# Second layer-norm activations turned by fp16 DMA transposes instead of TensorE, with single-buffered softmax weights and a re-staggered engine schedule

A Trainium2 kernel in raw Bass, reviewed for correctness before it was run.

## The reference

~~~python
import numpy as np
import jax
import jax.numpy as jnp
def _softmax(x, axis=-1):
    return jax.nn.softmax(x, axis=axis)
def _gelu(x):
    return jax.nn.gelu(x, approximate=True)
def _silu(x):
    return jax.nn.silu(x)
def _sigmoid(x):
    return jax.nn.sigmoid(x)
def _layernorm(x, axis=-1, eps=1e-05):
    m = jnp.mean(x, axis=axis, keepdims=True)
    v = jnp.var(x, axis=axis, keepdims=True)
    return (x - m) / jnp.sqrt(v + eps)
def _scatter_add(tgt, idx, src, axis=0):
    return tgt.at[idx].add(src)
def _segment_sum(src, seg, n):
    return jax.ops.segment_sum(src, seg, n)
kernel_name = 'mk_gnn_preln_d2_gnn_r8_71c7cb'
def setup_inputs(seed: int=0):
    np.random.seed(seed)
    _w = jnp.asarray
    def _rec_inputs():
        import jax
        import jax.numpy as jnp
        _gk = jax.random.key(seed)
        x = -0.0002928 + 1 * jax.random.normal(jax.random.fold_in(_gk, 1), (1024, 512), jnp.float32)
        src = jax.random.randint(jax.random.fold_in(_gk, 2), (16384,), 0, 1024, jnp.int32)
        dst = jnp.minimum((1024 * jax.random.uniform(jax.random.fold_in(_gk, 3), (16384,)) ** 2.0).astype(jnp.int32), 8191)
        _o = jnp.argsort(dst, stable=True)
        src = src[_o]
        dst = dst[_o]
        return (x, src, dst)
    x, src, dst = _rec_inputs()
    def _L0_gnn_setup():
        import jax, jax.numpy as jnp
        import numpy as np
        NEG = -1000000.0
        key = jax.random.key(seed)
        ks = jax.random.split(key, 8)
        N, D_IN, D_Q, D_K, E = (1024, 512, 512, 512, 32768)
        s = 1.0 / np.sqrt(D_IN)
        return {'x': jax.random.normal(ks[0], (N, D_IN), dtype=jnp.float32), 'edge_index': jax.random.randint(ks[1], (2, E), 0, N, dtype=jnp.int64), 'Wq': jax.random.normal(ks[2], (D_IN, D_Q), dtype=jnp.float32) * s, 'bq': jax.random.normal(ks[3], (D_Q,), dtype=jnp.float32) * 0.01, 'Wk': jax.random.normal(ks[4], (D_IN, D_K), dtype=jnp.float32) * s, 'bk': jax.random.normal(ks[5], (D_K,), dtype=jnp.float32) * 0.01, 'Wv': jax.random.normal(ks[6], (D_IN, D_K), dtype=jnp.float32) * s, 'bv': jax.random.normal(ks[7], (D_K,), dtype=jnp.float32) * 0.01}
    _L0_gnn_all = _L0_gnn_setup()
    _L0_gnn_in = {k: v for k, v in _L0_gnn_all.items() if k in ('Wq', 'bq', 'Wk', 'bk', 'Wv', 'bv')}
    del _L0_gnn_all
    def _L1_gnn_setup():
        import jax, jax.numpy as jnp
        import numpy as np
        N = 1250
        E = 20000
        IN_C = 512
        HID = 512
        OUT_C = 512
        BN_EPS = 1e-05
        key = jax.random.key(seed)
        ks = jax.random.split(key, 8)
        x = jax.random.normal(ks[0], (N, IN_C), dtype=jnp.float32)
        src = jax.random.randint(ks[1], (E,), 0, N)
        off = jax.random.randint(ks[2], (E,), 1, N)
        dst = (src + off) % N
        edge_index = jnp.stack([src, dst]).astype(jnp.int64)
        W1 = jax.random.normal(ks[3], (IN_C, HID), dtype=jnp.float32) * (1.0 / np.sqrt(IN_C))
        b1 = jnp.zeros((HID,), dtype=jnp.float32)
        gamma = jnp.ones((HID,), dtype=jnp.float32)
        beta = jnp.zeros((HID,), dtype=jnp.float32)
        W2 = jax.random.normal(ks[4], (HID, OUT_C), dtype=jnp.float32) * (1.0 / np.sqrt(HID))
        b2 = jnp.zeros((OUT_C,), dtype=jnp.float32)
        return {'x': x, 'W1': W1, 'b1': b1, 'gamma': gamma, 'beta': beta, 'W2': W2, 'b2': b2, 'edge_index': edge_index}
    _L1_gnn_all = _L1_gnn_setup()
    _L1_gnn_in = {k: v for k, v in _L1_gnn_all.items() if k in ('W1', 'b1', 'gamma', 'beta', 'W2', 'b2')}
    del _L1_gnn_all
    return {'x': x, 'src': src, 'dst': dst, 'L0_gnn_Wq': _L0_gnn_in['Wq'], 'L0_gnn_bq': _L0_gnn_in['bq'], 'L0_gnn_Wk': _L0_gnn_in['Wk'], 'L0_gnn_bk': _L0_gnn_in['bk'], 'L0_gnn_Wv': _L0_gnn_in['Wv'], 'L0_gnn_bv': _L0_gnn_in['bv'], 'L1_gnn_W1': _L1_gnn_in['W1'], 'L1_gnn_b1': _L1_gnn_in['b1'], 'L1_gnn_gamma': _L1_gnn_in['gamma'], 'L1_gnn_beta': _L1_gnn_in['beta'], 'L1_gnn_W2': _L1_gnn_in['W2'], 'L1_gnn_b2': _L1_gnn_in['b2']}
def reference(x, src, dst, L0_gnn_Wq, L0_gnn_bq, L0_gnn_Wk, L0_gnn_bk, L0_gnn_Wv, L0_gnn_bv, L1_gnn_W1, L1_gnn_b1, L1_gnn_gamma, L1_gnn_beta, L1_gnn_W2, L1_gnn_b2):
    import jax
    import jax.numpy as jnp
    def _L0_gnn_ref(x, edge_index, Wq, bq, Wk, bk, Wv, bv):
        import jax, jax.numpy as jnp
        import numpy as np
        NEG = -1000000.0
        q = x @ Wq + bq
        k = x @ Wk + bk
        v = x @ Wv + bv
        N = x.shape[0]
        adj = jnp.zeros((N, N), dtype=x.dtype).at[edge_index[0], edge_index[1]].set(1.0)
        a = q @ k.T / jnp.sqrt(jnp.asarray(q.shape[-1], dtype=x.dtype))
        a = a * adj + (1.0 - adj) * NEG
        attn = jax.nn.softmax(a, axis=-1)
        return attn @ v
    def _L1_gnn_ref(x, W1, b1, gamma, beta, W2, b2, edge_index):
        import jax, jax.numpy as jnp
        import numpy as np
        N = 1250
        E = 20000
        IN_C = 512
        HID = 512
        OUT_C = 512
        BN_EPS = 1e-05
        n = x.shape[0]
        loops = jnp.arange(n, dtype=edge_index.dtype)
        src = jnp.concatenate([edge_index[0], loops])
        dst = jnp.concatenate([edge_index[1], loops])
        deg = jax.ops.segment_sum(jnp.ones_like(dst, dtype=x.dtype), dst, num_segments=n)
        dinv = jnp.where(deg > 0, deg ** (-0.5), 0.0)
        w = dinv[src] * dinv[dst]
        def agg(h):
            return jax.ops.segment_sum(w[:, None] * h[dst], src, num_segments=n)
        h = x @ W1 + b1
        h = agg(h)
        mu = jnp.mean(h, axis=0)
        var = jnp.var(h, axis=0)
        h = gamma * (h - mu) * jax.lax.rsqrt(var + BN_EPS) + beta
        h = jax.nn.relu(h)
        h = h @ W2 + b2
        h = agg(h)
        return h
    edge_index = jnp.stack([src, dst])
    h = jnp.maximum(_layernorm(x, axis=-1), 0.0)
    x = x + _L0_gnn_ref(h, edge_index, L0_gnn_Wq, L0_gnn_bq, L0_gnn_Wk, L0_gnn_bk, L0_gnn_Wv, L0_gnn_bv)
    h = jnp.maximum(_layernorm(x, axis=-1), 0.0)
    x = x + _L1_gnn_ref(h, L1_gnn_W1, L1_gnn_b1, L1_gnn_gamma, L1_gnn_beta, L1_gnn_W2, L1_gnn_b2, edge_index)
    return x
_drawn_inputs = setup_inputs
def setup_inputs(seed=0):
    import zlib
    import numpy as np
    out = dict(_drawn_inputs(seed))
    spreads = {'L1_gnn_b1': (0.0, 0.1),
     'L1_gnn_gamma': (1.0, 0.2),
     'L1_gnn_beta': (0.0, 0.1),
     'L1_gnn_b2': (0.0, 0.1)}
    factors = {'L0_gnn_bq': 64.0, 'L0_gnn_bk': 64.0, 'L0_gnn_bv': 6.618}
    for name, (base, spread) in spreads.items():
        noise = np.random.default_rng([zlib.crc32(name.encode()), seed]).standard_normal(out[name].shape)
        drawn = base * np.exp(spread * noise) if base else spread * noise
        out[name] = jnp.asarray(drawn.astype(out[name].dtype))
    for name, factor in factors.items():
        out[name] = (out[name] * factor).astype(out[name].dtype)
    return out
~~~

## The kernel before

This version passed the check below.

Parts that the change does not touch are left out, as marked.

~~~python
from contextlib import ExitStack
import concourse.bass as bass
from concourse import mybir
P = 128
N = 1024
D = 512
E = 16384
NT = N // P
KC = D // P
NCH = E // P
HALF = 512
WIN = 64
NW = N // WIN
UNROLL = 4
RING = 4
ORDER = (14, 15) + tuple(range(14))
ITEM_BANKS = 4
LOADS = 2
XT = 4
ADJ = 2
P_UNIT = 32768.0
EXACT = 4096.0
SCALE = float(D) ** -0.5
NEG = -1.0e6
EPS = 1e-5
ALU = mybir.AluOpType
ACT = mybir.ActivationFunctionType
AX = mybir.AxisListType
F32 = mybir.dt.float32
F32R = mybir.dt.float32r
BF16 = mybir.dt.bfloat16
F16 = mybir.dt.float16
I32 = mybir.dt.int32
I16 = mybir.dt.int16
def gnn_kernel(nc, x, src, dst, Wq, bq, Wk, bk, Wv, bv, W1, b1, gamma, beta, W2, b2, out):
    ctx = ExitStack()
    def sb(name, shape, dt, where=ctx):
        return where.enter_context(nc.sbuf_tensor(name, shape, dt))
    def shared(*groups):
        made = []
        for g in groups:
            s = ExitStack()
            made += [sb(name, shape, dt, s) for name, shape, dt in g]
            s.close()
        return made
    def hold(name, kib):
        sb(name, [P, 256 * kib], F32)
    hT, pT, w2, _, w2_raw, g32 = shared(
        [("hT", [P, 2, KC, N], F32R)],
        [("pT", [P, 2, 2, NT, P], F32R), ("w2", [P, 2, KC, D], F32R)],
        [("pT_place", [P, 2, 2, NT, P], F32R), ("w2_raw", [P, 2, KC, D], F32)],
        [("g32", [P, KC, N], F32)])
    hold("region_hT", 32)
    wA, wA_raw, x1 = shared([("wA", [P, 2, KC, D], F32R)],
                            [("wA_raw", [P, 2, KC, D], F32)],
                            [("x1", [P, NT, D], F32)])
    hold("region_wA", 16)
    wB, wB_raw = shared([("wB", [P, 2, KC, D], F32R)], [("wB_raw", [P, 2, KC, D], F32)])
    hold("region_wB", 16)
    qh, _, src_oh, edge_i, edge_f, chunk1, hit, reach = shared(
        [("qh", [P, NT, 2, KC * P], F32R)],
        [("qh_first_half", [P, NT // 2, 2, KC * P], F32R), ("src_oh", [P, RING, UNROLL, HALF], BF16)],
        [("edge_i", [P, 2, P], I32), ("edge_f", [P, 2, P], F32), ("chunk1", [P, 2, NCH], F32),
         ("hit", [P, 2, NCH], F32), ("reach", [P, 2, NCH], F32)])
    hold("region_qh", 32)
    kT, cnt = shared([("kT", [P, 2, KC, N], F32R)], [("cnt", [P, NT, N], F32R)])
    hold("region_kT", 32)
    v, zT = shared([("v", [P, NT, 2, D], F32R)], [("zT", [P, 2, KC, N], F32R)])
    hold("region_v", 32)
    T = sb("T", [P, 2, N], F32)
    cnt16 = sb("cnt16", [P, NT, NT, P], I16)
    adj = sb("adj", [P, ADJ, N], I16)
    xt = sb("xt", [P, XT, D], F32)
    ht, iota = shared([("ht", [P, D], F32)], [("iota", [P, HALF], F16)])
    hold("region_ht", 2)
# ... lines 76 to 110 left out
    ps = ctx.enter_context(nc.psum_tensor("ps", [P, 8, HALF], F32))
    bank = lambda b: ps[:, b, :]
    sem_names = """
    ident_zeroed ident_ready zeros_ready pad_ready iota_ready tables_ready consts
    dst_in src_in ext_ready ext_ps edge_f_ready ecol_ps ecol_ready drel_ready lim_ready lim_ps bounds_ready
    x_in0 x_in1 x_in2 x_in3 bk_in bcol_in bias_in b1_in
    wA_in0 wA_in1 wB_in0 wB_in1 w2_in0 w2_in1 w00_hi w_hi w_lo wp_lo
    bn1_ready ln_coef h_ready item_ps item_hi item_lo hT_half_used
    onehots onehots_used c_done c16 loops_added adj_in0 adj_in1 adj_in2 adj_in3
    deg_ready degm_ready degm_ps flag_ready dinv_ready
    s_ps mask_set masked top_ready exp_done rinv_ready p16_hi p16_lo p16_hi_in p16_lo_in p_hi p_lo pv_ps xb_ready x1_ready
    bn_ready ln2_coef h2_ready h2T_ps h2T_hi h2T_lo w1_ps h1_tmp h1_hi h1_lo
    cnt_act cnt_dve bc_ps bc_ready agg1_ps g_ready g_stats z_coef z_ready z_hi z_lo
    w2_ps h2b_tmp h2b_hi h2b_lo agg2_ps out_ready out_done0 out_done1 out_done2 out_done3
    res_ready res_used pool_step dve_step
    """.split()
    S = {n: ctx.enter_context(nc.semaphore(n)) for n in sem_names}
    first_items = [("h", t, 0) for t in range(KC)]
    first_keys = [("k", 0, c) for c in range(KC)]
    ahead = [first_keys, [],
             [("v", 0, 0), ("h", 4, 0)], [("v", 1, 0), ("h", 5, 0)], [("v", 2, 0), ("h", 6, 0)], [("v", 3, 0), ("h", 7, 0)],
             [("v", 4, 0)], [("k", 1, 0), ("k", 1, 1)], [("k", 1, 2), ("k", 1, 3)], [("v", 5, 0)], [("v", 6, 0)],
             [("v", 7, 0)], [("q", 0, 0)], [("q", 0, 1)], [("q", 0, 2)], [("q", 0, 3)]]
    items = first_items + sum(ahead, []) + [("q", 1, c) for c in range(KC)]
    nth = lambda item: items.index(item) + 1
    item_bank = lambda item: 2 + item[2] if item in first_keys else 4 + items.index(item) % ITEM_BANKS
    def item_dest(item, part):
        what, n, c = item
        if what == "h":
            return hT[:, part, :, n * P:(n + 1) * P]
        if what == "k":
            return kT[:, part, c, n * HALF:(n + 1) * HALF]
        if what == "q":
            return qh[:, 4 * n:4 * n + 4, part, c * P:(c + 1) * P]
        return v[:, n, part, :]
    def item_ps(item):
        ps_ = bank(item_bank(item))
# ... lines 148 to 158 left out
    ACT_COUNTS, DVE_COUNTS = (0, 1, 2, 3), (4, 5, 6, 7)
    block = ctx.enter_context(nc.Block())
    @block.sync
    def _(sp):
        sp.dma_start(edge_i[:, 0, :], dst.rearrange("(c j) -> c j", j=P)).then_inc(S["dst_in"], 16)
        sp.dma_start(edge_i[:, 1, :], src.rearrange("(c j) -> c j", j=P)).then_inc(S["src_in"], 16)
        def load_x(n):
            if XT <= n < NT + XT:
                sp.wait_ge(S["h_ready"], n - XT + 1)
            if n >= NT + XT:
                sp.wait_ge(S["x1_ready"], n - NT - XT + 1)
            sp.dma_start(xt[:, n % XT, :], x[(n % NT) * P:(n % NT + 1) * P, :]).then_inc(S[f"x_in{n % XT}"], 16)
        def turn_counts(t):
            if t == 0:
                sp.wait_ge(S["c16"], 2 * NW)
            if t >= ADJ:
                sp.wait_ge(S["masked"], t - ADJ + 1)
            sp.dma_start_transpose(adj[:, t % ADJ, :].rearrange("p (b n) -> p b n", b=NT),
                                   cnt16[:, t, :, :].rearrange("p b n -> p (b n)")).then_inc(
                S[f"adj_in{t % ADJ}"], 16)
        def load_w(i):
# ... lines 180 to 183 left out
        for t in range(XT):
            load_x(t)
        load_w(0)
        sp.dma_start(bcol[:, 1, :], bk.rearrange("(c p) -> p c", p=P),
                     allow_slow_non_contiguous=True).then_inc(S["bk_in"], 16)
        load_w(1)
        for i, b in ((0, bq), (2, gamma), (3, beta)):
            sp.dma_start(bcol[:, i, :], b.rearrange("(c p) -> p c", p=P),
                         allow_slow_non_contiguous=True).then_inc(S["bcol_in"], 16)
        for t in range(XT, NT):
            load_x(t)
        sp.dma_start(bias_row[:, 0, :], bv.rearrange("(o n) -> o n", o=1).to_broadcast([P, D])).then_inc(S["bias_in"], 16)
        sp.dma_start(bias_row[:, 1, :], b1.rearrange("(o n) -> o n", o=1).to_broadcast([P, D])).then_inc(S["b1_in"], 16)
        for t in range(XT):
            load_x(NT + t)
        sp.wait_ge(S["item_ps"], nth(("k", 1, KC - 1)))
        load_w(2)
        sp.wait_ge(S["item_ps"], nth(("v", NT - 1, 0)))
        load_w(3)
        def turn_p(t, part, split, done, landed):
            sp.wait_ge(S[split], t + 1)
            if t >= 1:
                sp.wait_ge(S[done], t)
            sp.dma_start_transpose(p16T[:, part, :, :], p16[:, part, :]).then_inc(S[landed], 16)
        for t in range(ADJ):
            turn_counts(t)
        for t in range(NT):
            turn_p(t, 0, "p16_hi", "p_hi", "p16_hi_in")
            turn_p(t, 1, "p16_lo", "p_lo", "p16_lo_in")
            if t == 0:
                sp.wait_ge(S["item_ps"], len(items))
                load_w(4)
            if t + ADJ < NT:
                turn_counts(t + ADJ)
            if XT <= t + 3 < NT:
                load_x(NT + t + 3)
        sp.wait_ge(S["xb_ready"], NT)
        sp.dma_start(bias_row[:, 0, :], b2.rearrange("(o n) -> o n", o=1).to_broadcast([P, D])).then_inc(S["bias_in"], 16)
        for t in range(NT):
            sp.wait_ge(S["out_ready"], t + 1)
            sp.dma_start(out[t * P:(t + 1) * P, :], xt[:, t % XT, :]).then_inc(S[f"out_done{t % XT}"], 16)
        for u in range(XT):
            sp.wait_ge(S[f"out_done{u}"], 16 * NT // XT)
    @block.gpsimd
    def _(pool):
        def pw(out_, in_, w):
            return pool.tensor_tensor(out_, in_, half_pow[:, 0:w], ALU.pow)
        pool.memset(ident[:, :], 0.0).then_inc(S["ident_zeroed"], 1)
        pool.iota(iota_w[:, :, :].rearrange("p (a d) u -> p a d u", a=2), pattern=[[N, 2], [1, WIN], [0, UNROLL]], base=0,
                  channel_multiplier=0, allow_small_or_imprecise_dtypes=True)
# ... lines 234 to 248 left out
        pool.wait_ge(S["ident_ready"], 1)
        pool.tensor_copy(identb[:, :], ident[:, :]).then_inc(S["consts"], 1)
        n_steps = [0]
        def step(ins):
# ... lines 253 to 255 left out
        def ln1(t):
# ... lines 257 to 260 left out
            step(pw(lnc[:, 2, p], lnc[:, 1, p], 2))
            pool.tensor_tensor(lnc[:, 3, p], lnc[:, 0, p], lnc[:, 2, p], ALU.mult).then_inc(S["ln_coef"], 2)
        def split_w(i, loads=range(LOADS)):
            for j in loads:
                pool.wait_ge(S["w_hi"], w_hi_count(i, j))
                pool.tensor_tensor(weight_load(i, j, "lo"), weight_load(i, j, "raw"), weight_load(i, j, "hi").bitcast(F32),
                                   ALU.subtract).then_inc(S["wp_lo"], 1)
        for t in range(0, NT, 2):
            ln1(t)
        pool.wait_ge(S["deg_ready"], 1)
        pw(dinv[:, :], deg[:, :], NT).then_inc(S["dinv_ready"], 1)
        def add_bv(t):
            n = NT + t
            if t == 0:
                pool.wait_ge(S["bias_in"], 16)
            pool.wait_ge(S[f"x_in{n % XT}"], 16 * (n // XT + 1))
            pool.tensor_tensor(xt[:, n % XT, :], xt[:, n % XT, :], bias_row[:, 0, :], ALU.add).then_inc(S["xb_ready"], 1)
        def mask_fill(t):
            if t >= 2:
                pool.wait_ge(S["p16_lo"], t - 1)
            pool.memset(T[:, t % 2, :], NEG / SCALE).then_inc(S["mask_set"], 1)
        def ln2_coef(t):
            pool.wait_ge(S["bn_ready"], t + 1)
            step(pool.tensor_scalar(lnb[:, 0, t:t + 1], bnag[:, t, 1:2], 1.0, EPS, ALU.mult, ALU.add))
            step(pw(lnb[:, 1, t:t + 1], lnb[:, 0, t:t + 1], 1))
            pool.tensor_scalar(lnb[:, 2, t:t + 1], bnag[:, t, 0:1], lnb[:, 1, t:t + 1], -1.0, ALU.mult,
                               ALU.mult).then_inc(S["ln2_coef"], 1)
        mask_fill(0)
        mask_fill(1)
        for t in range(XT):
            add_bv(t)
        split_w(3)
        for t in range(NT):
            ln2_coef(t)
            if t + XT < NT:
                add_bv(t + XT)
            if t + 2 < NT:
                mask_fill(t + 2)
            if 0 <= t - 1 < LOADS:
                split_w(4, (t - 1,))
        for c in range(KC):
            pool.wait_ge(S["g_stats"], c + 1)
            step(pool.tensor_scalar(bnc[:, 0, c:c + 1], bnag[:, c, 1:2], 1.0, EPS, ALU.mult, ALU.add))
            step(pw(bnc[:, 1, c:c + 1], bnc[:, 0, c:c + 1], 1))
            if c == 0:
                pool.wait_ge(S["bcol_in"], 48)
            step(pool.tensor_tensor(bnc[:, 2, c:c + 1], bnc[:, 1, c:c + 1], bcol[:, 2, c:c + 1], ALU.mult))
            step(pool.tensor_tensor(bnc[:, 0, c:c + 1], bnag[:, c, 0:1], bnc[:, 2, c:c + 1], ALU.mult))
            pool.tensor_tensor(bnc[:, 3, c:c + 1], bcol[:, 3, c:c + 1], bnc[:, 0, c:c + 1],
                               ALU.subtract).then_inc(S["z_coef"], 1)
    @block.scalar
    def _(act):
        def split_w(i, loads=range(LOADS)):
            for j in loads:
                act.wait_ge(S[f"{weights[i][3]}{j}"], weights[i][4])
                act.activation(weight_load(i, j, "hi"), weight_load(i, j, "raw"),
                               ACT.Copy).then_inc(S["w_hi"], 1)
        def layer_norm(t):
            act.wait_ge(S["ln_coef"], t + 1)
            if t >= KC:
                act.wait_ge(S["item_ps"], nth(("h", t - KC, 0)))
            act.activation(T[:, (t % KC) // 2, (t % 2) * D:(t % 2 + 1) * D], xt[:, t % XT, :], ACT.Relu,
                           bias=lnc[:, 3, t:t + 1], scale=lnc[:, 2, t:t + 1]).then_inc(S["h_ready"], 1)
        def counts(i):
            w = ORDER[i]
# ... lines 326 to 331 left out
        def hi_of(item):
            what, n, c = item
            act.wait_ge(S["item_ps"], nth(item))
            if what in "kq":
                if item == ("q", 1, 0):
# ... lines 337 to 339 left out
            else:
                act.activation(item_dest(item, 0), item_ps(item), ACT.Copy).then_inc(S["item_hi"], 1)
        for t in range(KC):
            layer_norm(t)
# ... lines 344 to 362 left out
        def softmax_exp(t):
            act.wait_ge(S["top_ready"], t + 1)
            act.activation(T[:, t % 2, :], T[:, t % 2, :], ACT.Exp, bias=smx[:, 1, t:t + 1], scale=SCALE,
                           accum_out=smx[:, 2, t:t + 1]).then_inc(S["exp_done"], 1)
        def p16_hi(t):
            act.wait_ge(S["exp_done"], t + 1)
            if t >= 1:
                act.wait_ge(S["p16_hi_in"], 16 * t)
            act.activation(p16[:, 0, :], T[:, t % 2, :], ACT.Copy, scale=P_UNIT).then_inc(S["p16_hi"], 1)
        def p_hi(t):
            act.wait_ge(S["p16_hi_in"], 16 * (t + 1))
            if t >= 2:
                act.wait_ge(S["pv_ps"], t - 1)
            act.activation(pT[:, t % 2, 0, :, :], p16T[:, 0, :, :], ACT.Copy, scale=1.0 / P_UNIT).then_inc(S["p_hi"], 1)
        def h2_relu(t):
            act.wait_ge(S["ln2_coef"], t + 1)
            if t >= 1:
                act.wait_ge(S["h2T_ps"], t)
            act.activation(ht[:, :], x1[:, t, :], ACT.Relu, bias=lnb[:, 2, t:t + 1],
                           scale=lnb[:, 1, t:t + 1]).then_inc(S["h2_ready"], 1)
        def h2T_hi(t):
            act.wait_ge(S["h2T_ps"], t + 1)
            if t >= 1:
                act.wait_ge(S["w1_ps"], t)
            act.activation(hnT[:, 0, :], bank(7), ACT.Copy).then_inc(S["h2T_hi"], 1)
        def h1_hi(t):
            act.wait_ge(S["h1_tmp"], t + 1)
            act.activation(qh[:, t, 0, :], vb[:, t % 2, :], ACT.Copy, scale=dinv[:, t:t + 1]).then_inc(S["h1_hi"], 1)
        def count_parts(blocks):
            for b in blocks:
                act.activation(cnt[:, b, :].rearrange("p (s n) -> p s n", n=P), cnt16[:, :, b, :], ACT.Copy).then_inc(S["cnt_act"], 1)
        act.wait_ge(S["dinv_ready"], 1)
        for i in range(NT + 2):
            if 2 <= i <= NT:
                p_hi(i - 1)
            if i >= 2:
                h2_relu(i - 2)
                h2T_hi(i - 2)
            if i < NT:
                softmax_exp(i)
            if i == 1:
                act.wait_ge(S["hT_half_used"], 1)
                p_hi(0)
            if i < NT:
                p16_hi(i)
            if i == 0:
                hi_of(("q", 1, 1))
                split_w(3)
            if i == 1:
                hi_of(("q", 1, 2))
                hi_of(("q", 1, 3))
            if i == NT + 1:
                act.wait_ge(S["bc_ps"], 1)
                act.activation(T[:, 1, :], ps[:, 4:6, :].rearrange("p a n -> p (a n)"),
                               ACT.Copy).then_inc(S["bc_ready"], 1)
            if i >= 2:
                h1_hi(i - 2)
            if 0 <= i - 3 < LOADS:
                split_w(4, (i - 3,))
            if i == NT - 1:
                act.wait_ge(S["s_ps"], NT)
                act.wait_ge(S["loops_added"], NT)
                count_parts(ACT_COUNTS)
        for c in range(KC):
            act.wait_ge(S["z_coef"], c + 1)
            act.activation(g32[:, c, :], g32[:, c, :], ACT.Relu, bias=bnc[:, 3, c:c + 1],
                           scale=bnc[:, 2, c:c + 1]).then_inc(S["z_ready"], 1)
            act.wait_ge(S["z_ready"], c + 1)
            act.activation(zT[:, 0, c, :], g32[:, c, :], ACT.Copy).then_inc(S["z_hi"], 1)
        for t in range(NT):
            act.wait_ge(S["h2b_tmp"], t + 1)
            act.activation(qh[:, t, 0, :], vb[:, t % 2, :], ACT.Copy, scale=dinv[:, t:t + 1]).then_inc(S["h2b_hi"], 1)
    @block.vector
    def _(dve):
# ... lines 437 to 446 left out
        dve.wait_ge(S["src_in"], 16)
        step(dve.tensor_scalar(edge_f[:, 1, :], edge_i[:, 1, :], float(HALF), float(N), ALU.is_ge, ALU.mult))
        step(dve.tensor_tensor(edge_f[:, 0, :], edge_f[:, 1, :], edge_i[:, 0, :], ALU.add))
        dve.scalar_tensor_tensor(out=edge_f[:, 1, :], in0=edge_f[:, 1, :], scalar=-0.5, in1=edge_i[:, 1, :], op0=ALU.mult,
                                 op1=ALU.add).then_inc(S["edge_f_ready"], 1)
        def stats(t):
            for u in (t, t + 1):
                dve.wait_ge(S[f"x_in{u % XT}"], 16 * (u // XT + 1))
                ins = dve.bn_stats(bnst1[:, u, :], xt[:, u % XT, :])
            step(ins)
# ... lines 457 to 478 left out
        dve.wait_ge(S["lim_ps"], 1)
        dve.tensor_scalar(lohi[0:1, :], bank(0)[0:1, 0:NW], float(NCH), None, ALU.add).then_inc(S["bounds_ready"], 1)
        dve.wait_ge(S["bounds_ready"], 1)
        dve.wait_ge(S["ecol_ready"], 2)
# ... lines 483 to 486 left out
        def split_w(i, j):
# ... lines 488 to 491 left out
            dve.tensor_tensor(weight_load(i, j, "lo"), weight_load(i, j, "raw"),
                              weight_load(i, j, "hi").bitcast(F32), ALU.subtract).then_inc(S["w_lo"], 1)
        def lo_of(item):
            what, n, c = item
            dve.wait_ge(S["item_hi"], nth(item))
            hi = item_dest(item, 0).bitcast(F32)
            if what in "kq":
                dve.scalar_tensor_tensor(out=item_dest(item, 1), in0=item_ps(item),
                                         scalar=bcol[:, "qk".index(what), c:c + 1], in1=hi, op0=ALU.add,
                                         op1=ALU.subtract).then_inc(S["item_lo"], 1)
            else:
                dve.tensor_tensor(item_dest(item, 1), item_ps(item), hi, ALU.subtract).then_inc(S["item_lo"], 1)
        made = dve.alloc_register("made")
        dve.reg_mov(made, 0)
# ... lines 506 to 563 left out
        def large_flag():
            dve.wait_ge(S["degm_ps"], 1)
            step(dve.tensor_reduce(degm[0:1, 1:2], bank(6)[0:1, 0:P], AX.X, ALU.max))
            step(dve.tensor_scalar(degm[0:1, 2:3], degm[0:1, 1:2], EXACT, None, ALU.is_gt))
            dve.tensor_copy(flag[0:1, 0:1], degm[0:1, 2:3]).then_inc(S["flag_ready"], 1)
        def mask_and_max(t):
# ... lines 570 to 576 left out
            step(dve.tensor_reduce(smx[:, 0, t:t + 1], T[:, t % 2, :], AX.X, ALU.max))
            dve.tensor_scalar(smx[:, 1, t:t + 1], smx[:, 0, t:t + 1], -SCALE, None, ALU.mult).then_inc(S["top_ready"], 1)
        def p16_lo(t):
            dve.wait_ge(S["p16_hi"], t + 1)
            if t >= 1:
                dve.wait_ge(S["p16_lo_in"], 16 * t)
            dve.scalar_tensor_tensor(out=p16[:, 1, :], in0=T[:, t % 2, :], scalar=P_UNIT, in1=p16[:, 0, :], op0=ALU.mult,
                                     op1=ALU.subtract).then_inc(S["p16_lo"], 1)
            dve.wait_ge(S["exp_done"], t + 1)
            dve.reciprocal(smx[:, 3, t:t + 1], smx[:, 2, t:t + 1]).then_inc(S["rinv_ready"], 1)
        def p_lo(t):
            dve.wait_ge(S["p16_lo_in"], 16 * (t + 1))
            if t >= 2:
                dve.wait_ge(S["pv_ps"], t - 1)
            dve.tensor_scalar(pT[:, t % 2, 1, :, :], p16T[:, 1, :, :], 1.0 / P_UNIT, None, ALU.mult).then_inc(S["p_lo"], 1)
        def residual(t):
            n = NT + t
            dve.wait_ge(S["xb_ready"], t + 1)
            dve.wait_ge(S["rinv_ready"], t + 1)
            dve.wait_ge(S["pv_ps"], t + 1)
            dve.scalar_tensor_tensor(out=x1[:, t, :], in0=bank(4), scalar=smx[:, 3, t:t + 1], in1=xt[:, n % XT, :],
                                     op0=ALU.mult, op1=ALU.add).then_inc(S["x1_ready"], 1)
            dve.wait_ge(S["x1_ready"], t + 1)
            step(dve.bn_stats(bnst[:, 0, :], x1[:, t, :]))
            dve.bn_aggr(bnag[:, t, :], bnst[:, 0:1, :]).then_inc(S["bn_ready"], 1)
            dve.wait_ge(S["bn_ready"], t + 1)
        def h2T_lo(t):
            dve.wait_ge(S["h2T_hi"], t + 1)
            dve.tensor_tensor(hnT[:, 1, :], bank(7), hnT[:, 0, :].bitcast(F32), ALU.subtract).then_inc(S["h2T_lo"], 1)
        def h1_tmp(t):
            dve.wait_ge(S["w1_ps"], t + 1)
            dve.tensor_tensor(vb[:, t % 2, :], bank(7), bias_row[:, 1, :], ALU.add).then_inc(S["h1_tmp"], 1)
        def h1_lo(t):
            dve.wait_ge(S["h1_hi"], t + 1)
            dve.scalar_tensor_tensor(out=qh[:, t, 1, :], in0=vb[:, t % 2, :], scalar=dinv[:, t:t + 1],
                                     in1=qh[:, t, 0, :].bitcast(F32), op0=ALU.mult,
                                     op1=ALU.subtract).then_inc(S["h1_lo"], 1)
        dve.wait_ge(S["b1_in"], 16)
        for i in range(NT + 2):
            if 2 <= i <= NT:
                p_lo(i - 1)
            if i >= 2:
                h2T_lo(i - 2)
            if i < NT:
                mask_and_max(i)
                add_loops(i)
            if i == 0:
                large_flag()
            if i == 1:
                dve.wait_ge(S["hT_half_used"], 1)
                p_lo(0)
            if i >= 2:
                h1_tmp(i - 2)
            if i < NT:
                p16_lo(i)
            if i == 0:
                lo_of(("q", 1, 1))
            if i == 1:
                lo_of(("q", 1, 2))
                lo_of(("q", 1, 3))
            if i >= 2:
                h1_lo(i - 2)
            if i == NT - 1:
                dve.wait_ge(S["loops_added"], NT)
                for b in DVE_COUNTS:
                    dve.tensor_copy(cnt[:, b, :].rearrange("p (s n) -> p s n", n=P), cnt16[:, :, b, :]).then_inc(S["cnt_dve"], 1)
            if 1 <= i <= NT:
                residual(i - 1)
        def z_lo(c):
            dve.wait_ge(S["z_hi"], c + 1)
            dve.tensor_tensor(zT[:, 1, c, :], g32[:, c, :], zT[:, 0, c, :].bitcast(F32),
                              ALU.subtract).then_inc(S["z_lo"], 1)
        dve.wait_ge(S["flag_ready"], 1)
        large = dve.value_load(flag[0:1, 0:1], min_val=0, max_val=1)
        def rest_of_counts(g, cols, h_cols=None):
            with dve.If(large > 0):
                with dve.Fori(0, NT) as d:
                    dve.wait_ge(S["res_used"], d + g * NT + 1)
# ... lines 655 to 658 left out
                    dve.tensor_tensor(res[:, 0:w].rearrange("p (s n) -> p s n", n=P),
                                      cnt16[:, cols.start // P:cols.stop // P, bass.ds(d, 1), :].rearrange(
                                          "p s t n -> p (s t) n"),
                                      cnt[:, bass.ds(d, 1), cols].rearrange("p t (s n) -> p (t s) n", n=P).bitcast(F32),
                                      ALU.subtract).then_inc(S["res_ready"], 1)
        dve.wait_ge(S["cnt_act"], len(ACT_COUNTS))
        dve.wait_ge(S["bc_ready"], 1)
        for c in range(KC):
            for n in range(2):
# ... lines 668 to 670 left out
                dve.tensor_tensor(g32[:, c, n * HALF:(n + 1) * HALF], bank(g),
                                  T[:, 1, n * HALF:(n + 1) * HALF], ALU.mult).then_inc(S["g_ready"], 1)
                dve.wait_ge(S["g_ready"], g + 1)
                step(dve.bn_stats(bnst[:, n, :], g32[:, c, n * HALF:(n + 1) * HALF]))
# ... lines 675 to 680 left out
        for t in range(NT + 1):
# ... lines 682 to 686 left out
            if t >= 1:
                u = t - 1
                dve.wait_ge(S["h2b_hi"], u + 1)
                dve.scalar_tensor_tensor(out=qh[:, u, 1, :], in0=vb[:, u % 2, :], scalar=dinv[:, u:u + 1],
                                         in1=qh[:, u, 0, :].bitcast(F32), op0=ALU.mult,
                                         op1=ALU.subtract).then_inc(S["h2b_lo"], 1)
        for t in range(NT):
            rest_of_counts(2 * KC + t, slice(t * P, (t + 1) * P))
            dve.wait_ge(S["agg2_ps"], t + 1)
            if t >= XT:
                dve.wait_ge(S[f"out_done{t % XT}"], 16 * (t // XT))
            dve.scalar_tensor_tensor(out=xt[:, t % XT, :], in0=bank(t), scalar=dinv[:, t:t + 1],
                                     in1=x1[:, t, :], op0=ALU.mult, op1=ALU.add).then_inc(S["out_ready"], 1)
    @block.tensor
    def _(pe):
        def three(out_, stat, mov, first, last):
            pe.matmul(out_, stat(1), mov(0), start=first, stop=False)
            pe.matmul(out_, stat(0), mov(1), start=False, stop=False)
# ... lines 705 to 719 left out
        def make(item):
            what, n, c = item
            i = nth(item)
            if i > ITEM_BANKS:
                pe.wait_ge(S["item_lo"], max(n for n, other in enumerate(items[:i - 1], 1)
                                             if item_bank(other) == item_bank(item)))
            if what == "h":
# ... lines 727 to 731 left out
                return
            pe.wait_ge(S["item_lo"], nth(("h", n if what == "v" else 4 * n + 3, 0)))
            if (n, c) == (0, 0):
                pe.wait_ge(S["w_lo"], LOADS * ("kvq".index(what) + 1))
# ... lines 736 to 768 left out
        pe.wait_ge(S["lim_ready"], 1)
        pe.transpose(bank(0)[:, 0:P], lim[:, 4:5].to_broadcast([P, P]), ident[:, :]).then_inc(S["lim_ps"], 1)
        make(("h", 2, 0))
        make(("h", 3, 0))
        pe.wait_ge(S["bounds_ready"], 1)
        def keys_pass(c, part, other, ks, first=False, last=False):
            for k in ks:
                m = pe.matmul(bank(item_bank(first_keys[c])), wA[:, part, k, c * P:(c + 1) * P], hT[:, other, k, 0:HALF],
# ... lines 777 to 782 left out
        half = KC // LOADS
        pe.wait_ge(S["item_hi"], nth(("h", KC - 1, 0)))
        pe.wait_ge(S["w00_hi"], 1)
        pe.wait_ge(S["ecol_ready"], 2)
        for c in range(KC):
            if c >= 2:
                pe.wait_ge(S["item_lo"], nth(("h", c - 2, 0)))
            keys_pass(c, 0, 0, range(half), first=True)
        pe.wait_ge(S["w_hi"], w_hi_count(0, 1))
        for c in range(KC):
            keys_pass(c, 0, 0, range(half, KC))
        pe.wait_ge(S["item_lo"], nth(("h", KC - 1, 0)))
        for c in range(KC):
            keys_pass(c, 0, 1, range(KC))
# ... lines 797 to 808 left out
        def scores(t):
            if t == 0:
                pe.wait_ge(S["c16"], 2 * NW)
                pe.wait_ge(S["item_lo"], nth(("q", 0, KC - 1)))
            if t == 4:
                pe.wait_ge(S["item_lo"], len(items))
            if t >= 2:
                pe.wait_ge(S["masked"], t - 1)
            for n in range(2):
                for k in range(KC):
                    if (n, k) == (1, KC - 1) and t >= 2:
                        h2_turn(t - 2)
                    m = three(bank(2 * (t % 2) + n), lambda a: qh[:, t, a, k * P:(k + 1) * P],
                              lambda a: kT[:, a, k, n * HALF:(n + 1) * HALF], k == 0, k == KC - 1)
            m.then_inc(S["s_ps"], 1)
        def weighted_v(t):
            pe.wait_ge(S["p_hi"], t + 1)
            pe.wait_ge(S["p_lo"], t + 1)
            if t >= 1:
                pe.wait_ge(S["x1_ready"], t)
            for k in range(NT):
                m = three(bank(4), lambda a: pT[:, t % 2, a, k, :], lambda a: v[:, k, a, :], k == 0, k == NT - 1)
            m.then_inc(S["pv_ps"], 1)
        def h2_turn(t):
            pe.wait_ge(S["h2_ready"], t + 1)
            if t == 0:
                pe.wait_ge(S["item_lo"], nth(("q", 1, 3)))
            if t >= 1:
                pe.wait_ge(S["h1_tmp"], t)
            for k in range(KC):
                m = pe.transpose(bank(7)[:, k * P:(k + 1) * P], ht[:, k * P:(k + 1) * P], ident[:, :])
            m.then_inc(S["h2T_ps"], 1)
        def times_w1(t):
            pe.wait_ge(S["h2T_lo"], t + 1)
            if t == 0:
                pe.wait_ge(S["wp_lo"], LOADS)
            for k in range(KC):
                m = three(bank(7), lambda a: hnT[:, a, k * P:(k + 1) * P], lambda a: wB[:, a, k, :],
                          k == 0, k == KC - 1)
            m.then_inc(S["w1_ps"], 1)
        def rest_of_counts(g, product):
            with pe.If(large > 0):
                with pe.Fori(0, NT) as d:
                    pe.wait_ge(S["res_ready"], d + g * NT + 1)
                    product(1, d)
                    product(0, d).then_inc(S["res_used"], 1)
        def agg1(groups, ds):
            for g in groups:
                c, n = divmod(g, 2)
                for d in ds:
                    if g == 0:
                        pe.wait_ge(S["h1_lo"], d + 1)
                        if d in ACT_COUNTS:
                            pe.wait_ge(S["cnt_act"], ACT_COUNTS.index(d) + 1)
                        else:
                            pe.wait_ge(S["cnt_dve"], DVE_COUNTS.index(d) + 1)
                    for a in (1, 0):
                        last = d == NT - 1 and a == 0
                        if last:
                            rest_of_counts(g, lambda a, d: pe.matmul(bank(g), res_h[:, a, :], res[:, :], start=False,
                                                                     stop=False, skip_group_check=True))
                        m = pe.matmul(bank(g), qh[:, d, a, c * P:(c + 1) * P],
                                      cnt[:, d, n * HALF:(n + 1) * HALF], start=(d == 0 and a == 1), stop=last)
                if NT - 1 in ds:
                    m.then_inc(S["agg1_ps"], 1)
        for i in range(NT):
            scores(i)
            if i == 0:
                pe.wait_ge(S["degm_ready"], 1)
                pe.wait_ge(S["item_lo"], nth(("q", 0, 2)))
                pe.transpose(bank(6)[:, 0:P], degm[:, 0:1].to_broadcast([P, P]), ident[:, :]).then_inc(S["degm_ps"], 1)
                make(("q", 1, 1))
            if i == 1:
                make(("q", 1, 2))
                make(("q", 1, 3))
            if i >= 2:
                times_w1(i - 2)
            if i >= 1:
                weighted_v(i - 1)
        pe.wait_ge(S["flag_ready"], 1)
        large = pe.value_load(flag[0:1, 0:1], min_val=0, max_val=1)
        pe.sem_inc(S["res_used"], 1)
        early = (0, 4, 1, 5, 2, 3)
        pe.wait_ge(S["masked"], NT - 1)
        agg1((0, 1), early)
        h2_turn(NT - 2)
        times_w1(NT - 2)
        weighted_v(NT - 1)
        pe.wait_ge(S["masked"], NT)
        agg1((2, 3), early)
        h2_turn(NT - 1)
        pe.wait_ge(S["dinv_ready"], 1)
        pe.wait_ge(S["p_lo"], NT)
        for b in range(NT):
            m = pe.transpose(ps[:, 4 + b // 4, (b % 4) * P:(b % 4 + 1) * P], dinv[:, b:b + 1].to_broadcast([P, P]), ident[:, :])
        m.then_inc(S["bc_ps"], 1)
        agg1((0, 1, 2, 3), range(NT - 2, NT - 1))
        times_w1(NT - 1)
        pe.wait_ge(S["bc_ready"], 1)
        agg1((4, 5), range(0, NT - 1))
        agg1((0, 1, 2, 3, 4, 5), range(NT - 1, NT))
        pe.wait_ge(S["h1_tmp"], NT)
        agg1((6, 7), range(0, NT))
        def times_w2(t, ks):
            if 0 in ks:
                pe.wait_ge(S["g_ready"], t + 1)
            for k in ks:
                m = three(bank(t), lambda a: zT[:, a, k, t * P:(t + 1) * P], lambda a: w2[:, a, k, :],
                          k == 0, k == KC - 1)
            if KC - 1 in ks:
# ... lines 919 to 951 left out
_INS = ["x", "src", "dst", "L0_gnn_Wq", "L0_gnn_bq", "L0_gnn_Wk", "L0_gnn_bk", "L0_gnn_Wv", "L0_gnn_bv",
        "L1_gnn_W1", "L1_gnn_b1", "L1_gnn_gamma", "L1_gnn_beta", "L1_gnn_W2", "L1_gnn_b2"]
def kernel(**inputs):
# ... lines 955 to 959 left out
    for name in _INS:
        a = np.ascontiguousarray(inputs[name])
        arrays[name + "_in"] = a
        args.append(nc.dram_tensor(name + "_in", a.shape, mybir.dt.from_np(a.dtype), kind="ExternalInput").ap())
    args.append(nc.dram_tensor("out_0", (N, D), F32, kind="ExternalOutput").ap())
# ... lines 965 to 968 left out
~~~

## The change

The change takes the transposes of the second layer norm's output off TensorE. ScalarE and VectorE split `ht`, scaled by `H_UNIT`, into an fp16 high part and an fp16 remainder. The sync queue turns both parts with DMA transposes, and the two engines scale them back into `hnT` for the W1 product. Room for the new buffers comes from keeping one `pT` instead of two. The per-tile loops are re-staggered by one trip, and the count conversions are spread out, so that TensorE waits less.

~~~diff
--- before.py
+++ after.py
@@ -18,8 +18,9 @@
 LOADS = 2
 XT = 4
 ADJ = 2
 P_UNIT = 32768.0
+H_UNIT = 2048.0
 EXACT = 4096.0
 SCALE = float(D) ** -0.5
 NEG = -1.0e6
 EPS = 1e-5
@@ -44,11 +45,12 @@
             s.close()
         return made
     def hold(name, kib):
         sb(name, [P, 256 * kib], F32)
-    hT, pT, w2, _, w2_raw, g32 = shared(
+    hT, pT, h16, h16T, _, w2, _, w2_raw, g32 = shared(
         [("hT", [P, 2, KC, N], F32R)],
-        [("pT", [P, 2, 2, NT, P], F32R), ("w2", [P, 2, KC, D], F32R)],
+        [("pT", [P, 2, NT, P], F32R), ("h16", [P, 2, D], F16), ("h16T", [P, 2, KC, P], F16), ("unused", [P, 2 * D], F32),
+         ("w2", [P, 2, KC, D], F32R)],
         [("pT_place", [P, 2, 2, NT, P], F32R), ("w2_raw", [P, 2, KC, D], F32)],
         [("g32", [P, KC, N], F32)])
     hold("region_hT", 32)
     wA, wA_raw, x1 = shared([("wA", [P, 2, KC, D], F32R)],
@@ -118,9 +120,9 @@
     bn1_ready ln_coef h_ready item_ps item_hi item_lo hT_half_used
     onehots onehots_used c_done c16 loops_added adj_in0 adj_in1 adj_in2 adj_in3
     deg_ready degm_ready degm_ps flag_ready dinv_ready
     s_ps mask_set masked top_ready exp_done rinv_ready p16_hi p16_lo p16_hi_in p16_lo_in p_hi p_lo pv_ps xb_ready x1_ready
-    bn_ready ln2_coef h2_ready h2T_ps h2T_hi h2T_lo w1_ps h1_tmp h1_hi h1_lo
+    bn_ready ln2_coef h2_ready h16_hi h16_lo h16_hi_in h16_lo_in h2T_hi h2T_lo w1_ps h1_tmp h1_hi h1_lo
     cnt_act cnt_dve bc_ps bc_ready agg1_ps g_ready g_stats z_coef z_ready z_hi z_lo
     w2_ps h2b_tmp h2b_hi h2b_lo agg2_ps out_ready out_done0 out_done1 out_done2 out_done3
     res_ready res_used pool_step dve_step
     """.split()
@@ -204,20 +206,29 @@
             sp.wait_ge(S[split], t + 1)
             if t >= 1:
                 sp.wait_ge(S[done], t)
             sp.dma_start_transpose(p16T[:, part, :, :], p16[:, part, :]).then_inc(S[landed], 16)
+        def turn_h2(t, part, split, done, landed):
+            sp.wait_ge(S[split], t + 1)
+            if t >= 1:
+                sp.wait_ge(S[done], t)
+            sp.dma_start_transpose(h16T[:, part, :, :], h16[:, part, :]).then_inc(S[landed], 16)
         for t in range(ADJ):
             turn_counts(t)
-        for t in range(NT):
-            turn_p(t, 0, "p16_hi", "p_hi", "p16_hi_in")
-            turn_p(t, 1, "p16_lo", "p_lo", "p16_lo_in")
+        for t in range(NT + 1):
+            if t < NT:
+                turn_p(t, 0, "p16_hi", "p_hi", "p16_hi_in")
+                turn_p(t, 1, "p16_lo", "p_lo", "p16_lo_in")
             if t == 0:
                 sp.wait_ge(S["item_ps"], len(items))
                 load_w(4)
+            if XT <= t + 3 < NT:
+                load_x(NT + t + 3)
             if t + ADJ < NT:
                 turn_counts(t + ADJ)
-            if XT <= t + 3 < NT:
-                load_x(NT + t + 3)
+            if t >= 1:
+                turn_h2(t - 1, 0, "h16_hi", "h2T_hi", "h16_hi_in")
+                turn_h2(t - 1, 1, "h16_lo", "h2T_lo", "h16_lo_in")
         sp.wait_ge(S["xb_ready"], NT)
         sp.dma_start(bias_row[:, 0, :], b2.rearrange("(o n) -> o n", o=1).to_broadcast([P, D])).then_inc(S["bias_in"], 16)
         for t in range(NT):
             sp.wait_ge(S["out_ready"], t + 1)
@@ -290,13 +301,13 @@
         for t in range(XT):
             add_bv(t)
         split_w(3)
         for t in range(NT):
+            if t + 2 < NT:
+                mask_fill(t + 2)
             ln2_coef(t)
             if t + XT < NT:
                 add_bv(t + XT)
-            if t + 2 < NT:
-                mask_fill(t + 2)
             if 0 <= t - 1 < LOADS:
                 split_w(4, (t - 1,))
         for c in range(KC):
             pool.wait_ge(S["g_stats"], c + 1)
@@ -370,40 +381,54 @@
                 act.wait_ge(S["p16_hi_in"], 16 * t)
             act.activation(p16[:, 0, :], T[:, t % 2, :], ACT.Copy, scale=P_UNIT).then_inc(S["p16_hi"], 1)
         def p_hi(t):
             act.wait_ge(S["p16_hi_in"], 16 * (t + 1))
-            if t >= 2:
-                act.wait_ge(S["pv_ps"], t - 1)
-            act.activation(pT[:, t % 2, 0, :, :], p16T[:, 0, :, :], ACT.Copy, scale=1.0 / P_UNIT).then_inc(S["p_hi"], 1)
+            if t >= 1:
+                act.wait_ge(S["pv_ps"], t)
+            act.activation(pT[:, 0, :, :], p16T[:, 0, :, :], ACT.Copy, scale=1.0 / P_UNIT).then_inc(S["p_hi"], 1)
         def h2_relu(t):
             act.wait_ge(S["ln2_coef"], t + 1)
             if t >= 1:
-                act.wait_ge(S["h2T_ps"], t)
+                act.wait_ge(S["h16_lo"], t)
             act.activation(ht[:, :], x1[:, t, :], ACT.Relu, bias=lnb[:, 2, t:t + 1],
                            scale=lnb[:, 1, t:t + 1]).then_inc(S["h2_ready"], 1)
         def h2T_hi(t):
-            act.wait_ge(S["h2T_ps"], t + 1)
+            act.wait_ge(S["h16_hi_in"], 16 * (t + 1))
             if t >= 1:
                 act.wait_ge(S["w1_ps"], t)
-            act.activation(hnT[:, 0, :], bank(7), ACT.Copy).then_inc(S["h2T_hi"], 1)
+            act.activation(hnT[:, 0, :], h16T[:, 0, :, :].rearrange("p k n -> p (k n)"), ACT.Copy,
+                           scale=1.0 / H_UNIT).then_inc(S["h2T_hi"], 1)
+        def h16_hi(t):
+            act.wait_ge(S["h2_ready"], t + 1)
+            if t >= 1:
+                act.wait_ge(S["h16_hi_in"], 16 * t)
+            act.activation(h16[:, 0, :], ht[:, :], ACT.Copy, scale=H_UNIT).then_inc(S["h16_hi"], 1)
         def h1_hi(t):
             act.wait_ge(S["h1_tmp"], t + 1)
             act.activation(qh[:, t, 0, :], vb[:, t % 2, :], ACT.Copy, scale=dinv[:, t:t + 1]).then_inc(S["h1_hi"], 1)
         def count_parts(blocks):
             for b in blocks:
                 act.activation(cnt[:, b, :].rearrange("p (s n) -> p s n", n=P), cnt16[:, :, b, :], ACT.Copy).then_inc(S["cnt_act"], 1)
         act.wait_ge(S["dinv_ready"], 1)
-        for i in range(NT + 2):
+        for i in range(NT + 3):
+            if i >= NT:
+                h1_hi(i - 3)
+            if i == NT:
+                count_parts(ACT_COUNTS[3:])
+            if 2 <= i <= NT + 1:
+                h2_relu(i - 2)
+                h16_hi(i - 2)
             if 2 <= i <= NT:
                 p_hi(i - 1)
-            if i >= 2:
-                h2_relu(i - 2)
+            if 2 <= i <= NT + 1:
                 h2T_hi(i - 2)
             if i < NT:
                 softmax_exp(i)
             if i == 1:
                 act.wait_ge(S["hT_half_used"], 1)
                 p_hi(0)
+            if 3 <= i < NT:
+                h1_hi(i - 3)
             if i < NT:
                 p16_hi(i)
             if i == 0:
                 hi_of(("q", 1, 1))
@@ -414,16 +439,14 @@
             if i == NT + 1:
                 act.wait_ge(S["bc_ps"], 1)
                 act.activation(T[:, 1, :], ps[:, 4:6, :].rearrange("p a n -> p (a n)"),
                                ACT.Copy).then_inc(S["bc_ready"], 1)
-            if i >= 2:
-                h1_hi(i - 2)
             if 0 <= i - 3 < LOADS:
                 split_w(4, (i - 3,))
             if i == NT - 1:
                 act.wait_ge(S["s_ps"], NT)
                 act.wait_ge(S["loops_added"], NT)
-                count_parts(ACT_COUNTS)
+                count_parts(ACT_COUNTS[:3])
         for c in range(KC):
             act.wait_ge(S["z_coef"], c + 1)
             act.activation(g32[:, c, :], g32[:, c, :], ACT.Relu, bias=bnc[:, 3, c:c + 1],
                            scale=bnc[:, 2, c:c + 1]).then_inc(S["z_ready"], 1)
@@ -585,11 +608,11 @@
             dve.wait_ge(S["exp_done"], t + 1)
             dve.reciprocal(smx[:, 3, t:t + 1], smx[:, 2, t:t + 1]).then_inc(S["rinv_ready"], 1)
         def p_lo(t):
             dve.wait_ge(S["p16_lo_in"], 16 * (t + 1))
-            if t >= 2:
-                dve.wait_ge(S["pv_ps"], t - 1)
-            dve.tensor_scalar(pT[:, t % 2, 1, :, :], p16T[:, 1, :, :], 1.0 / P_UNIT, None, ALU.mult).then_inc(S["p_lo"], 1)
+            if t >= 1:
+                dve.wait_ge(S["pv_ps"], t)
+            dve.tensor_scalar(pT[:, 1, :, :], p16T[:, 1, :, :], 1.0 / P_UNIT, None, ALU.mult).then_inc(S["p_lo"], 1)
         def residual(t):
             n = NT + t
             dve.wait_ge(S["xb_ready"], t + 1)
             dve.wait_ge(S["rinv_ready"], t + 1)
@@ -600,49 +623,69 @@
             step(dve.bn_stats(bnst[:, 0, :], x1[:, t, :]))
             dve.bn_aggr(bnag[:, t, :], bnst[:, 0:1, :]).then_inc(S["bn_ready"], 1)
             dve.wait_ge(S["bn_ready"], t + 1)
         def h2T_lo(t):
-            dve.wait_ge(S["h2T_hi"], t + 1)
-            dve.tensor_tensor(hnT[:, 1, :], bank(7), hnT[:, 0, :].bitcast(F32), ALU.subtract).then_inc(S["h2T_lo"], 1)
+            dve.wait_ge(S["h16_lo_in"], 16 * (t + 1))
+            if t >= 1:
+                dve.wait_ge(S["w1_ps"], t)
+            dve.tensor_scalar(hnT[:, 1, :], h16T[:, 1, :, :].rearrange("p k n -> p (k n)"), 1.0 / H_UNIT, None,
+                              ALU.mult).then_inc(S["h2T_lo"], 1)
+        def h16_lo(t):
+            dve.wait_ge(S["h16_hi"], t + 1)
+            if t >= 1:
+                dve.wait_ge(S["h16_lo_in"], 16 * t)
+            dve.scalar_tensor_tensor(out=h16[:, 1, :], in0=ht[:, :], scalar=H_UNIT, in1=h16[:, 0, :], op0=ALU.mult,
+                                     op1=ALU.subtract).then_inc(S["h16_lo"], 1)
         def h1_tmp(t):
             dve.wait_ge(S["w1_ps"], t + 1)
             dve.tensor_tensor(vb[:, t % 2, :], bank(7), bias_row[:, 1, :], ALU.add).then_inc(S["h1_tmp"], 1)
         def h1_lo(t):
             dve.wait_ge(S["h1_hi"], t + 1)
             dve.scalar_tensor_tensor(out=qh[:, t, 1, :], in0=vb[:, t % 2, :], scalar=dinv[:, t:t + 1],
                                      in1=qh[:, t, 0, :].bitcast(F32), op0=ALU.mult,
                                      op1=ALU.subtract).then_inc(S["h1_lo"], 1)
+        def count_parts(blocks):
+            for b in blocks:
+                dve.tensor_copy(cnt[:, b, :].rearrange("p (s n) -> p s n", n=P), cnt16[:, :, b, :]).then_inc(S["cnt_dve"], 1)
         dve.wait_ge(S["b1_in"], 16)
-        for i in range(NT + 2):
+        for i in range(NT + 3):
+            if i >= NT:
+                h1_tmp(i - 3)
+                h1_lo(i - 3)
+            if 2 <= i <= NT + 1:
+                h16_lo(i - 2)
             if 2 <= i <= NT:
                 p_lo(i - 1)
-            if i >= 2:
-                h2T_lo(i - 2)
+            if i == NT:
+                count_parts(DVE_COUNTS[2:])
             if i < NT:
                 mask_and_max(i)
                 add_loops(i)
+            if 3 <= i < NT:
+                h1_tmp(i - 3)
+            if 2 <= i <= NT + 1:
+                h2T_lo(i - 2)
+            if 3 <= i < NT:
+                h1_lo(i - 3)
             if i == 0:
                 large_flag()
+                p16_lo(0)
+                lo_of(("q", 1, 1))
             if i == 1:
                 dve.wait_ge(S["hT_half_used"], 1)
                 p_lo(0)
-            if i >= 2:
-                h1_tmp(i - 2)
-            if i < NT:
-                p16_lo(i)
-            if i == 0:
-                lo_of(("q", 1, 1))
-            if i == 1:
+                p16_lo(1)
                 lo_of(("q", 1, 2))
                 lo_of(("q", 1, 3))
-            if i >= 2:
-                h1_lo(i - 2)
             if i == NT - 1:
                 dve.wait_ge(S["loops_added"], NT)
-                for b in DVE_COUNTS:
-                    dve.tensor_copy(cnt[:, b, :].rearrange("p (s n) -> p s n", n=P), cnt16[:, :, b, :]).then_inc(S["cnt_dve"], 1)
+                count_parts(DVE_COUNTS[:1])
             if 1 <= i <= NT:
                 residual(i - 1)
+            if 2 <= i < NT:
+                p16_lo(i)
+            if i == NT - 1:
+                count_parts(DVE_COUNTS[1:2])
         def z_lo(c):
             dve.wait_ge(S["z_hi"], c + 1)
             dve.tensor_tensor(zT[:, 1, c, :], g32[:, c, :], zT[:, 0, c, :].bitcast(F32),
                               ALU.subtract).then_inc(S["z_lo"], 1)
@@ -815,10 +858,8 @@
             if t >= 2:
                 pe.wait_ge(S["masked"], t - 1)
             for n in range(2):
                 for k in range(KC):
-                    if (n, k) == (1, KC - 1) and t >= 2:
-                        h2_turn(t - 2)
                     m = three(bank(2 * (t % 2) + n), lambda a: qh[:, t, a, k * P:(k + 1) * P],
                               lambda a: kT[:, a, k, n * HALF:(n + 1) * HALF], k == 0, k == KC - 1)
             m.then_inc(S["s_ps"], 1)
         def weighted_v(t):
@@ -826,23 +867,18 @@
             pe.wait_ge(S["p_lo"], t + 1)
             if t >= 1:
                 pe.wait_ge(S["x1_ready"], t)
             for k in range(NT):
-                m = three(bank(4), lambda a: pT[:, t % 2, a, k, :], lambda a: v[:, k, a, :], k == 0, k == NT - 1)
+                m = three(bank(4), lambda a: pT[:, a, k, :], lambda a: v[:, k, a, :], k == 0, k == NT - 1)
             m.then_inc(S["pv_ps"], 1)
-        def h2_turn(t):
-            pe.wait_ge(S["h2_ready"], t + 1)
-            if t == 0:
-                pe.wait_ge(S["item_lo"], nth(("q", 1, 3)))
-            if t >= 1:
-                pe.wait_ge(S["h1_tmp"], t)
-            for k in range(KC):
-                m = pe.transpose(bank(7)[:, k * P:(k + 1) * P], ht[:, k * P:(k + 1) * P], ident[:, :])
-            m.then_inc(S["h2T_ps"], 1)
         def times_w1(t):
+            pe.wait_ge(S["h2T_hi"], t + 1)
             pe.wait_ge(S["h2T_lo"], t + 1)
             if t == 0:
                 pe.wait_ge(S["wp_lo"], LOADS)
+                pe.wait_ge(S["item_lo"], len(items))
+            if t >= 1:
+                pe.wait_ge(S["h1_tmp"], t)
             for k in range(KC):
                 m = three(bank(7), lambda a: hnT[:, a, k * P:(k + 1) * P], lambda a: wB[:, a, k, :],
                           k == 0, k == KC - 1)
             m.then_inc(S["w1_ps"], 1)
@@ -880,26 +916,24 @@
                 make(("q", 1, 1))
             if i == 1:
                 make(("q", 1, 2))
                 make(("q", 1, 3))
+            if i >= 1:
+                weighted_v(i - 1)
             if i >= 2:
                 times_w1(i - 2)
-            if i >= 1:
-                weighted_v(i - 1)
         pe.wait_ge(S["flag_ready"], 1)
         large = pe.value_load(flag[0:1, 0:1], min_val=0, max_val=1)
         pe.sem_inc(S["res_used"], 1)
-        early = (0, 4, 1, 5, 2, 3)
+        early = (0, 4, 1, 2, 3, 5)
         pe.wait_ge(S["masked"], NT - 1)
         agg1((0, 1), early)
-        h2_turn(NT - 2)
+        weighted_v(NT - 1)
         times_w1(NT - 2)
-        weighted_v(NT - 1)
         pe.wait_ge(S["masked"], NT)
         agg1((2, 3), early)
-        h2_turn(NT - 1)
+        pe.wait_ge(S["x1_ready"], NT)
         pe.wait_ge(S["dinv_ready"], 1)
-        pe.wait_ge(S["p_lo"], NT)
         for b in range(NT):
             m = pe.transpose(ps[:, 4 + b // 4, (b % 4) * P:(b % 4 + 1) * P], dinv[:, b:b + 1].to_broadcast([P, P]), ident[:, :])
         m.then_inc(S["bc_ps"], 1)
         agg1((0, 1, 2, 3), range(NT - 2, NT - 1))
~~~

## The check

The check is the build for the chip, then a run in the instruction-level simulator with its race detector on. The run must end, and the outputs must be finite and agree with the reference within bounds. The ways it can end:

A. it passes
B. a data race: two accesses to the same memory (SBUF, PSUM or DRAM) that nothing orders, a PSUM bank conflict among them
C. a semaphore race: a wait that different increments can meet, or an increment or clear that is not ordered with a wait and can change what the wait sees
D. deadlock or hang: instructions wait on each other for ever, whether the build finds the cycle, the simulator stops, or the run times out
E. NaN or inf turns up in an output or on the way
F. wrong values: finite, but they differ from the reference by more than the check allows
G. a read of memory that was never written or still holds another tile's data, or an access out of bounds
H. the build refuses the kernel: no space, an operand or instruction that the hardware rules do not allow, or a check of the builder such as low-precision accumulation
I. the chip stops the program with an error

## The review, before the run

**Memory map of region_hT.** `pT` is 2·8·128·4 B = 8 KiB, `h16` and `h16T` are 2 KiB each, and `unused` is 4 KiB. That totals 16 KiB, so `w2` still starts exactly where `w2_raw` does. The unpacking has nine names for nine tensors.
- The new buffers lie in part 0 of `hT`. ScalarE writes `h16` first at i=2, after `hi_of(("q", 1, 3))` waited for the last item's matmuls. VectorE is likewise past `lo_of(("q", 1, 3))`. SP has waited `item_ps >= len(items)`.
- `g32` later covers `pT`, `h16` and `h16T`. Its writes follow `agg1_ps`, hence `h1_lo` 8, `w1_ps` 8, `h2T_hi` 8 and `h2T_lo` 8.

**New buffers.**
- `ht`: `h2_relu(t)` waits `h16_lo >= t`. That covers VectorE's read and, through `h16_hi`, ScalarE's own read.
- `h16` part 0: rewritten after `h16_hi_in >= 16*t`. VectorE's read of it is already covered by the `h16_lo` wait.
- `h16` part 1: rewritten after `h16_lo_in >= 16*t`.
- `h16T`: `turn_h2` waits `h2T_hi >= t` or `h2T_lo >= t`, so one DMA at a time is open on each semaphore.
- `hnT`: both writers wait `w1_ps >= t`. `times_w1` waits for both parts.
- `pT`, single buffer: `p_hi(t)` and `p_lo(t)` wait `pv_ps >= t`.

All transposes go out from SP. The Trainium skill's DMA page warns of corruption only between different transposing streams.

**PSUM.**
- Bank 7: first use waits `item_lo >= len(items)`, later uses wait `h1_tmp >= t`, and the final aggregation waits `h1_tmp >= NT`.
- Bank 4: `weighted_v(7)` waits `x1_ready` 7, and the `dinv` transposes wait `x1_ready` 8.
- `T[:, 1, :]`: the removed `p_lo >= NT` wait is now met inside `weighted_v(NT - 1)`, earlier on PE, so the overwrite at i=9 still follows `p16_lo(7)`.

**Trip counts.** `h1_hi`, `h1_tmp` and `h1_lo` run for 0..4 at i=3..7 and 5..7 at i=8..10. The h16 and h2T steps run for 0..7 at i=2..9, and `turn_h2` at SP trips 1..8. `p16_lo` covers 0, 1 and 2..7. `cnt_act` reaches 4 as 3+1. `cnt_dve` reaches 4 as 1+1+2, in the order 4, 5, 6, 7 that PE's indices expect.

**Deadlock in the steady state.** `turn_h2(i-2)` is in SP trip i-1, after `turn_p(i-1)`, so `p_hi(i-1)` and `p_lo(i-1)` do not depend on it. The `load_x` moved earlier waits `x1_ready >= t`. `residual(t-1)` supplies this in VectorE trip t, using counts SP turned in trip t-2.
Pool's `mask_fill(t+2)` waits `p16_lo(t)`, which runs before the `residual(t)` that `ln2_coef(t)` needs. Pool trip 2 can block on `split_w(4, (1,))` until ScalarE trip 4 ends, but `mask_fill(4)` and `ln2_coef(2)` have gone first.

**Deadlock in the tail, least trusted.** `agg1((0, 1), early)` needs `h1_lo` 6, `cnt_act` 4 and `cnt_dve` 2 before `weighted_v(7)`.
- `w1_ps` 6 comes from PE trip 7. `h1_tmp(5)`, `h1_hi(5)` and `h1_lo(5)` then open trip 8, and count part 3 follows on ScalarE at once. Count part 5 closed VectorE trip 7.
- None of this needs `pv_ps` 8. `residual(7)` comes after `p_lo(7)` and `h2T_lo(6)`, which PE needs.
- `h1_hi(6)` and `h2T_hi(7)` precede ScalarE's `bc_ps` wait. `h1_lo(6)` comes before the d=6 matmuls need it. The chain closes.

**Layout and numerics.** `h16T[p, k, n]` = `h16[n, 128k+p]`, the layout the TensorE transposes gave and the convention `p16T` uses. A layer-norm value over 512 elements is at most √511 ≈ 22.6, so the scaled value is at most about 46300, under fp16's 65504. The two parts keep about 22 bits. Both parts are fully written before they are read. The dtypes and operand forms follow the `p16` path, which already builds.

**What remains.** Lines not shown, such as whatever shares space with `hnT` or `vb`. Their first writes still follow all item matmuls.

A 88%, B 4%, C 1%, D 3%, E 0.5%, F 1.5%, G 0.5%, H 1%, I 0.5%
Forecast: A.

## The result

The version passed the check. It also gave the right result on a Trainium2 chip.

## Which parts matter

Each of these was run through the same check:

- the change without its part at lines 830 to 901 (from `m = three(bank(4), lambda a: pT[:, t % 2, a, k, :], lambda a: v[:, k, `) of the kernel before: was refused by the build ("IndexError: too many indices for AP: access pattern is 4-dimensional, but 5 were indexed /   line 928, in _: weighted_v(i - 1) /   line 871, in weighted_v: m = three(bank(4), lambda a: pT[:, t % 2, a, k, :], lambda a: v[:, k, a, :], k == 0, k == NT - 1)")

## Why

The whole version passed the check. The only run with a part left out kept the old five-index `pT[:, t % 2, a, k, :]` on TensorE, and the build stopped there with "too many indices for AP". That run shows only that the new `pT` shape and its reader must change together. It says nothing of waits, so the orderings below rest on the code.

**Splitting one chain into two.** In the old code `h2T_lo` waited for `h2T_hi`, so TensorE's single wait on `h2T_lo` covered both halves of `hnT`. Now ScalarE and VectorE fill the halves independently, each after its own DMA.
- `pe.wait_ge(S["h2T_hi"], t + 1)` in `times_w1` is therefore a new need. No other wait visible on TensorE before it covers ScalarE's write: `p_hi(i - 1)` precedes `h2T_hi(i - 2)` in a ScalarE trip.
- With only the old wait, the read of `hnT[:, 0, :]` would be unordered (not run).

**One `ht`, now with a second reader.** `h2_relu(t)` waits `h16_lo >= t`. VectorE's read ends there, and `h16_lo` had itself waited for ScalarE's `h16_hi`. Other waits give the same order: `ln2_coef` follows `residual(t)`, which on VectorE comes after `h2T_lo(t-1)`, and that waited for the DMA that `h16_lo` let go. So a wait on `h16_hi` alone would probably not have raced here (not run).

**One `pT`.** `p_hi(t)` and `p_lo(t)` wait `pv_ps >= t`.
- Earlier waits give the same order. On VectorE, `residual(t-1)` waited `pv_ps >= t` one trip before.
- On ScalarE, `h2_relu(t-1)`, now ahead of `p_hi(t)`, waits for `ln2_coef`. That follows `bn_ready`, hence the same residual.
- So this place is safer than it looks: the old, weaker wait would probably not have raced here (not run).

**Place of the new DMAs on SP.** In code order, ScalarE trip t+1 does `h16_hi(t-1)`, `p_hi(t)`, `h2T_hi(t-1)` and later `p16_hi(t+1)`. SP trip t does `turn_p(t)` and then `turn_h2(t-1)`, so `h2T_hi(t-1)` gets its data before SP waits for `p16_hi(t+1)` in trip t+1.
- Had `turn_h2` come one trip later, after `turn_p`, ScalarE would stand at `h2T_hi(t-1)`, before `p16_hi(t+1)`. SP would stand at `turn_p(t+1)`, before the DMA that ScalarE needs. Neither could move (not run).

**The tail.** As before, TensorE does `agg1((0, 1), early)` before `weighted_v(NT - 1)`, but the change moves `h1_lo(5)` and count part 3 from trip 7 to trip 8. Nothing that `early` needs may wait for `pv_ps` 8.
- It needs `h1_lo` 6, `cnt_act` 4 and `cnt_dve` 2.
- `times_w1(5)` is in TensorE trip 7. `h1_tmp(5)`, `h1_hi(5)` and `h1_lo(5)` open trip 8.
- Count part 3 stands in ScalarE trip 8, before any wait on `residual(7)`. Count part 5 ends VectorE trip 7.
- If count part 3 stood after `h2_relu(7)` in ScalarE trip 9, it would wait for `residual(7)`, hence for `weighted_v(7)`. TensorE would be waiting for that count, ahead of `weighted_v(7)` (not run).

**Reused space.** `h16` lies 8 KiB into `hT`, past `pT`. Its first writer, ScalarE trip 2, has passed `hi_of(("q", 1, 3))`, which waited for the last item's matmuls.

**Numerics.** `H_UNIT` is a power of two, so scaling and unscaling add no rounding in these ranges. A layer-norm value over 512 elements is at most about 22.6, or about 46300 after scaling, under fp16's 65504. A unit of 4096 would overflow above about 16. Whether these inputs reach that is not shown.

The evidence does not settle which of the new waits are necessary, nor how close the output came to the bounds.

## On a chip

The simulator pass alone leaves open whether DMA transposes in flight disturb one another on silicon; the Trainium skill's page "DMA: Bandwidth & Descriptors" reports silent corruption between different transposing streams, and the visible code issues every DMA transpose from `sp`, one stream. The chip run gave the right result, which supports this but is not a proof for every timing.

## The review in hindsight

The forecast was right. The closest ordering was the tail, which the review named as least trusted and worked out with counts: `h1_lo` 6, `cnt_act` 4 and `cnt_dve` 2, and then "None of this needs `pv_ps` 8." That is the condition to check, because `weighted_v(NT - 1)` stands after `agg1((0, 1), early)` on TensorE, as it did before, while `h1_lo(5)` and count part 3 have moved into trip 8. The review also placed `turn_h2` against `turn_p` in the SP order.

Two points were thinner. "`times_w1` waits for both parts" is correct, but it does not say that the second wait became necessary when `h2T_lo` stopped following `h2T_hi`. That wait would have been easy to leave out. "`pT`, single buffer: `p_hi(t)` and `p_lo(t)` wait `pv_ps >= t`" is also correct, without noticing that `residual` and `h2_relu` already give the same order. Neither omission affects the outcome.

## What to carry to other kernels

When a serial chain of two producers becomes two independent ones, look at every consumer that waited only on the last link: it must now be ordered after each, by its own wait or by one that already covers it. When work stands ahead of another step on one engine and its producers move, list the exact counts it waits for and check that none comes from behind that step. When a buffer loses an index, its readers must change with it: here the build caught the one left behind, but that refusal says nothing of the waits.
